# A change to a kernel

A Trainium2 kernel in Tile for eight cores. Each change is traced through the code before it is run; then its result is given, and at the end why.

## The inputs

From the reference program:

~~~python
kernel_name = 'mk_adj_resnorm_d2_adj_r2_e39ee8'
~~~

The reference program's inputs, by name, type and shape, before any split over the cores:

~~~text
x: bfloat16 [4096, 128]
adj: bfloat16 [4096, 4096]
L0_gnn_d_list: bfloat16 [3, 4096]
L0_gnn_weight: bfloat16 [128, 128]
L0_gnn_filt: bfloat16 [3, 4096]
L0_gnn_bias: bfloat16 [128]
L1_gnn_W_in: bfloat16 [128, 128]
L1_gnn_W_out: bfloat16 [128, 128]
~~~

## The kernel

This version passes the check below.

~~~python
from contextlib import ExitStack
import concourse.bass as bass
from concourse import mybir
from concourse.replica_groups import get_cc_xor_peer_info
from concourse.masks import make_identity
F32 = mybir.dt.float32
BF = mybir.dt.bfloat16
ACTF = mybir.ActivationFunctionType
ALU = mybir.AluOpType
AX = mybir.AxisListType
ET = mybir.EngineType
GROUPS = [list(range(8))]
EPS = 1e-5
def input_shard_spec():
    return {}
def kernel(tc, ins, outs):
    nc = tc.nc
    x, adj = ins["x"], ins["adj"]
    w0, wi, wo = ins["L0_gnn_weight"], ins["L1_gnn_W_in"], ins["L1_gnn_W_out"]
    dl, fl, bias = ins["L0_gnn_d_list"], ins["L0_gnn_filt"], ins["L0_gnn_bias"]
    out = outs[0]
    adj_own = adj.rearrange("(q c b a e) j -> c q b a e j", q=4, c=8, b=2, a=32, e=2)
    x_own = x.rearrange("(q c b a e) f -> c q a b (e f)", q=4, c=8, b=2, a=32, e=2)
    x_all = x.rearrange("(q w a e) f -> q a w (e f)", q=4, w=16, a=32, e=2)
    dl_own = dl.rearrange("r (q c s) -> c (r q) s", q=4, c=8)
    fl_own = fl.rearrange("r (q c s) -> c (r q) s", q=4, c=8)
    out_v = out.rearrange("(q c b a e) f -> b q a c (e f)", q=4, c=8, b=2, a=32, e=2)
    with (
        tc.sbuf_pool(name="sb", bufs=1) as sb,
        tc.sbuf_pool(name="tmp", bufs=3) as tmp,
        tc.psum_pool(name="ps", bufs=1) as ps,
    ):
        def bank(n, shape=(128, 512), dt=F32):
            return ps.tile(list(shape), dt, name=f"bank{n}", tag=f"bank{n}")
        L = [
            [(j0, sb.tile([128, 4, n], BF, name=f"L{k}_{j0}")) for j0, n in cols]
            for k, cols in enumerate([((0, 512), (512, 512))] * 4)
        ]
        fill = sb.tile([128, 512], BF, name="fill")
        AT = sb.tile([128, 16, 16, 32], F32, name="AT")
        AN = [[sb.tile([128, 2, 512], BF, name=f"AN{u}_{b}") for b in range(2)] for u in range(8)]
        AU = [sb.tile([128, 16, 2, 64, 2], BF, name=f"AU{v}") for v in range(4)]
        X = sb.tile([128, 16, 258], BF, name="X")
        XO = sb.tile([128, 4, 128], BF, name="XO")
        Tm = [sb.tile([128, 128], BF, name=f"Tm{k}") for k in range(4)]
        Tall = [sb.tile([128, 8, 128], BF, name=f"Tall{k}") for k in range(4)]
        X1b = [sb.tile([128, 130], BF, name=f"X1b{k}") for k in range(4)]
        X1T = [sb.tile([128, 2, 128], BF, name=f"X1T{h}") for h in range(2)]
        Ym = [sb.tile([128, 2, 128], BF, name=f"Ym{h}") for h in range(2)]
        Yall = [sb.tile([128, 8, 2, 128], BF, name=f"Yall{h}") for h in range(2)]
        Qp = [sb.tile([128, 8, 128], BF, name=f"Qp{q}") for q in range(4)]
        Qall = [sb.tile([128, 8, 128], BF, name=f"Qall{q}") for q in range(4)]
        QT = sb.tile([128, 2, 4, 2, 32], BF, name="QT")
        W0 = sb.tile([128, 128], BF, name="W0")
        WI = sb.tile([128, 128], BF, name="WI")
        WO = sb.tile([128, 130], BF, name="WO")
        wo_in = sb.tile([128, 128], BF, name="wo_in")
        shift = sb.tile([128, 128], BF, name="shift")
        BI = sb.tile([1, 128], BF, name="BI")
        last_row = sb.tile([128, 1], F32, name="last_row")
        ones1 = sb.tile([1, 128], BF, name="ones1")
        ones12 = sb.tile([12, 1], F32, name="ones12")
        ident = sb.tile([128, 128], BF, name="ident")
        D = sb.tile([12, 128], BF, name="D")
        FL = sb.tile([12, 128], BF, name="FL")
        V = sb.tile([12, 128], F32, name="V")
        V2 = sb.tile([12, 2, 2, 4, 32], F32, name="V2")
        M4 = sb.tile([12, 4], F32, name="M4")
        S = sb.tile([128, 4], F32, name="S")
        G = [sb.tile([128, 256], BF, name=f"G{h}") for h in range(2)]
        RD = [sb.tile([128, 320], BF, name=f"RD{k}") for k in range(4)]
        kd = sb.tile([128, 128], BF, name="kd")
        SU = [sb.tile([128, 128], F32, name=f"SU{v}") for v in range(3)]
        eps = sb.tile([128, 1], F32, name="eps")
        dmy = sb.tile([128, 1], F32, name="dmy")
        dg = sb.tile([128, 4, 2], F32, name="dg")
        rowdeg = sb.tile([128, 4], F32, name="rowdeg")
        rdu = sb.tile([128, 4], F32, name="rdu")
        scale = [sb.tile([128, 1], F32, name=f"scale{v}") for v in range(4)]
        FU = [sb.tile([128, 128], BF, name=f"FU{v}") for v in range(4)]
        FA_all = sb.tile([128, 8, 2, 128], BF, name="FA_all")
        FB_all = [sb.tile([64, 8, 2, 128], BF, name=f"FB_all{b}") for b in range(2)]
        epsu = sb.tile([128, 4], F32, name="epsu")
        ATb = AT[:].rearrange("p w k c -> p w (k c)").bitcast(BF).rearrange("p w (i e) -> p w e i", e=2)
        def safe_deg(dst, deg):
            n = deg.shape[-1]
            z = tmp.tile([128, n], F32, name=f"z{n}")
            nc.vector.tensor_scalar(out=z[:], in0=deg, scalar1=0.0, scalar2=None, op0=ALU.is_le)
            nc.vector.scalar_tensor_tensor(out=dst, in0=deg, scalar=0.0, in1=z[:], op0=ALU.max, op1=ALU.add)
        def layernorm(srcs, dsts, eps_of, on_act, before_act=None):
            n = len(srcs)
            st = [tmp.tile([128, 6], F32, name=f"st{m}") for m in range(n)]
            mv = [tmp.tile([128, 2], F32, name=f"mv{m}") for m in range(n)]
            sd = [tmp.tile([128, 1], F32, name=f"sd{m}") for m in range(n)]
            rs = [tmp.tile([128, 1], F32, name=f"rs{m}") for m in range(n)]
            nm = tmp.tile([128, 1], F32, name="nm")
            for m in range(n):
                nc.vector.bn_stats(out=st[m][:], in_=srcs[m])
                nc.vector.bn_aggr(out=mv[m][:], in_=st[m][:])
                nc.scalar.activation(out=sd[m][:], in_=mv[m][:, 1:2], func=ACTF.Sqrt, bias=eps_of[m])
            for m in range(n):
                nc.vector.reciprocal(out=rs[m][:], in_=sd[m][:])
                if m in on_act:
                    nc.vector.scalar_tensor_tensor(
                        out=nm[:], in0=mv[m][:, 0:1], scalar=-1.0, in1=rs[m][:], op0=ALU.mult, op1=ALU.mult
                    )
                    if before_act:
                        before_act()
                    nc.scalar.activation(
                        out=dsts[m], in_=srcs[m], func=ACTF.Identity, scale=rs[m][:], bias=nm[:]
                    )
                else:
                    nc.vector.tensor_scalar(
                        out=dsts[m],
                        in0=srcs[m],
                        scalar1=mv[m][:, 0:1],
                        scalar2=rs[m][:],
                        op0=ALU.subtract,
                        op1=ALU.mult,
                    )
        with ExitStack() as stack:
            stack.enter_context(
                tc.manual_schedule(engines={ET.PE, ET.DVE, ET.Activation, ET.SP, ET.Pool})
            )
            nc.vector.memset(X[:, :, 0:1], 1.0)
            nc.vector.memset(X[:, :, 257:258], 1.0)
            nc.vector.memset(eps[:], EPS)
            for q in range(2):
                nc.scalar.dma_start(out=X[32 * q : 32 * q + 32, :, 1:257], in_=x_all[q])
            nc.gpsimd.memset(fill[:], 0.0)
            for t in (FA_all, *FB_all):
                nc.vector.memset(t[:], 0.0)
            cc = stack.enter_context(
                tc.collective(
                    replica_groups=GROUPS,
                    shared_outs=[t[:] for t in (*Tall, *Yall, *Qall, FA_all, *FB_all)],
                    sems=14,
                )
            )
            sems = cc.sems
            n_sent = [0]
            def send(dst, src, **pattern):
                sem = sems[n_sent[0]]
                n_sent[0] += 1
                inc = cc.remote_dma_broadcast_einops(dst[:], src, remote_sem=sem, **pattern)
                cc.wait_inc(sem, inc, acquire=[dst[:]])
            def keep_warm(n, b, cols=512):
                junk = bank(b)
                for _ in range(n):
                    nc.tensor.matmul(junk[:, 0:cols], lhsT=fill[:, 0:128], rhs=fill[:, 0:cols], start=True, stop=True)
            def to_rank0(arm, r):
                chip = arm.logical - arm.logical % 8
                return get_cc_xor_peer_info(chip + r, r, node_id_4=arm.node_id_4)
            def gather(parts):
                mine = sems[n_sent[0] : n_sent[0] + len(parts)]
                n_sent[0] += len(parts)
                for arm in tc.SwitchCoreId([ET.Pool]):
                    me = arm.logical % 8
                    peer = to_rank0(arm, me)
                    for (dst, moves), sem in zip(parts, mine):
                        for to, src in moves(me):
                            cc.remote_dma(
                                to,
                                src,
                                remote_sem=sem,
                                pid=peer.peer_pid,
                                routing_id=peer.peer_routing_id,
                                dma_engine_mask=peer.peer_dma_mask,
                            )
                    if me == 0:
                        inc = sum(to_rank0(arm, r).peer_dma_mask.bit_count() for r in range(8))
                        for (dst, moves), sem in zip(parts, mine):
                            cc.wait_inc(sem, inc * len(moves(0)), acquire=[dst[:]])
            pid_s = nc.sync.partition_id()
            nc.sync.dma_start(out=D[:], in_=dl_own[bass.ds(pid_s, 1)].rearrange("o r s -> (o r) s"))
            nc.sync.dma_start(out=FL[:], in_=fl_own[bass.ds(pid_s, 1)].rearrange("o r s -> (o r) s"))
            def load_cols(k):
                for g, (j0, tile) in enumerate(L[k]):
                    n = tile.shape[-1]
                    for q in range(4):
                        nc.sync.dma_start(
                            out=tile[32 * q : 32 * q + 32, :, :],
                            in_=adj_own[bass.ds(pid_s, 1), :, k // 2, :, k % 2, 1024 * q + j0 : 1024 * q + j0 + n].rearrange(
                                "o q a j -> a (o q) j"
                            ),
                        )
                    if k == 0 and g == 0:
                        for q in (2, 3):
                            nc.sync.dma_start(out=X[32 * q : 32 * q + 32, :, 1:257], in_=x_all[q])
            load_cols(0)
            nc.scalar.activation(out=dmy[:], in_=eps[:], func=ACTF.Sqrt, bias=eps[:])
            for k in (1, 2, 3):
                load_cols(k)
            def load_rows(u, b):
                nc.sync.dma_start(
                    out=AN[u][b][:],
                    in_=adj_own[bass.ds(pid_s, 1), :, b, :, :, 512 * u : 512 * u + 512].rearrange(
                        "o q a e j -> (o q) a e j"
                    ),
                )
            for u in range(4):
                load_rows(u, 0)
            make_identity(nc, ident[:])
            pid_g = nc.gpsimd.partition_id()
            nc.gpsimd.dma_start(out=BI[:], in_=bias[:].unsqueeze(0))
            nc.gpsimd.tensor_copy(
                out=XO[:].rearrange("p (b e) f -> p b (e f)", b=2), in_=X[:, bass.ds(2 * pid_g, 2), 1:257]
            )
            nc.vector.memset(ones1[:], 1.0)
            for k in range(4):
                nc.vector.memset(RD[k][:], 0.0)
            nc.vector.memset(ones12[:], 1.0)
            for k in range(4):
                nc.vector.memset(X1b[k][:, 0:1], 1.0)
            nc.vector.tensor_reduce(
                out=M4[:], in_=ident[0:12, 0:12].rearrange("p (r q) -> p q r", r=3), axis=AX.X, op=ALU.add
            )
            keep_warm(12, 4)
            keep_warm(4, 4)
            ups = [None, None]
            n_mm = [0, 0]
            def pass2(k, lo, hi, cores=range(8)):
                h = lo // 256
                if ups[h] is None:
                    ups[h] = bank(2 + 2 * h, (128, 256))
                for c in cores:
                    nc.tensor.matmul(
                        ups[h][:, lo - 256 * h : hi - 256 * h],
                        lhsT=Tall[k][:, c, :],
                        rhs=ATb[:, 2 * c + k // 2, k % 2, lo:hi],
                        start=(n_mm[h] == 0),
                        stop=(k == 3 and c == 7),
                        skip_group_check=True,
                    )
                    n_mm[h] += 1
            def pass1(k, acc, w0, w1):
                for w in range(w0, w1):
                    for e in range(2):
                        nc.tensor.matmul(
                            acc[:, e : e + 129],
                            lhsT=ATb[:, w, e, 128 * k : 128 * k + 128],
                            rhs=X[:, w, 129 * e : 129 * e + 129],
                            skip_group_check=True,
                            start=(w == 0 and e == 0),
                            stop=(w == 15 and e == 1),
                        )
            def col_slice(k, j0):
                at, tile = [t for t in L[k] if t[0] <= j0][-1]
                return tile[:, :, j0 - at : j0 - at + 256]
            def row_scale_inputs():
                nc.vector.tensor_tensor(out=V[:], in0=D[:], in1=D[:], op=ALU.mult)
                nc.vector.tensor_tensor(out=V[:], in0=V[:], in1=FL[:], op=ALU.mult)
                for q in range(4):
                    nc.vector.tensor_scalar(
                        out=V2[:, :, :, q, :],
                        in0=V[:].rearrange("p (b a e) -> p b e a", b=2, e=2),
                        scalar1=M4[:, q : q + 1],
                        scalar2=None,
                        op0=ALU.mult,
                    )
            def row_scale():
                sps = bank(2, (128, 4))
                for k in range(4):
                    nc.tensor.matmul(
                        sps[:, k : k + 1],
                        lhsT=V2[:, k // 2, k % 2].rearrange("p q a -> p (q a)"),
                        rhs=ones12[:],
                        start=True,
                        stop=True,
                    )
                nc.scalar.copy(out=S[:], in_=sps[:])
            def regroup(v, part):
                h, b = v // 2, v % 2
                ws = slice(8 * part, 8 * part + 8)
                nc.vector.tensor_copy(
                    out=AU[v][:, ws].rearrange("p w k i e -> p w k (i e)"),
                    in_=AT[:, ws, 8 * b : 8 * b + 8, :]
                    .rearrange("p w (k v h) c -> p w k v (h c)", k=2, v=2)[:, :, :, h, :]
                    .bitcast(BF),
                )
            acc = None
            zps = [bank(n, (128, 128)) for n in (3, 5, 6, 7)]
            for k in range(4):
                for wq in range(4):
                    nc.vector.transpose(
                        out=AT[:, 4 * wq : 4 * wq + 4, 4 * k : 4 * k + 4, :].rearrange("p w k c -> p k w c"),
                        in_=col_slice(k, 256 * wq)
                        .bitcast(F32)
                        .rearrange("p q (w a) -> p q w a", a=32),
                    )
                    if k == 0 and wq == 1:
                        row_scale_inputs()
                if k in (1, 2):
                    for part in range(2):
                        regroup(2 * k - 2, part)
                acc = bank(k % 2)
                if k == 0:
                    pass1(k, acc, 0, 8)
                    keep_warm(1, 4)
                    row_scale()
                    for m in range(4):
                        nc.tensor.matmul(zps[m][:], lhsT=ident[:], rhs=XO[:, m, :], start=True, stop=False)
                    pass1(k, acc, 8, 16)
                elif k == 1:
                    pass1(k, acc, 0, 8)
                    keep_warm(1, 4, 256)
                    pass1(k, acc, 8, 16)
                elif k == 2:
                    pass2(0, 0, 256)
                    pass1(k, acc, 0, 8)
                    pass2(0, 256, 384, range(4))
                    pass1(k, acc, 8, 12)
                    pass2(1, 0, 256, range(2))
                    pass1(k, acc, 12, 16)
                else:
                    pass2(0, 256, 384, range(4, 8))
                    pass2(1, 0, 256, range(2, 8))
                    pass2(1, 256, 384, range(4))
                    pass1(k, acc, 0, 8)
                    pass2(1, 256, 384, range(4, 6))
                    pass1(k, acc, 8, 12)
                    pass1(k, acc, 12, 16)
                if k == 0:
                    for m in range(4):
                        nc.tensor.matmul(zps[m][:], lhsT=ones1[:], rhs=BI[:], start=False, stop=False)
                nc.scalar.activation(out=Tm[k][:], in_=acc[:, 1:129], func=ACTF.Copy, scale=S[:, k : k + 1])
                send(Tall[k], Tm[k][:], repeat="R p f -> S p R f")
                nc.scalar.copy(out=dg[:, k, :], in_=acc[:, 0:258].rearrange("p (t s) -> p s t", s=129)[:, 0, :])
            nc.gpsimd.dma_start(out=WI[:], in_=wi[:, :])
            regroup(1, 0)
            nc.vector.tensor_copy(out=AN[0][1][:, 0, 0:1], in_=AU[1][:, 0, 0, 0, 0:1])
            for u, b in [(u, 1) for u in range(4)] + [(u, b) for b in range(2) for u in range(4, 8)]:
                load_rows(u, b)
                if (u, b) == (0, 1):
                    nc.sync.dma_start(out=W0[:], in_=w0[:, :])
            nc.sync.dma_start(out=wo_in[:], in_=wo[:, :])
            pass2(1, 256, 384, range(6, 8))
            pass2(0, 384, 512)
            pass2(2, 0, 256)
            pass2(1, 384, 512, range(5))
            pass2(3, 0, 256)
            def evac_update(h):
                nc.scalar.copy(out=G[h][:], in_=ups[h][:])
            def add_update(h):
                for m in range(2):
                    nc.tensor.matmul(
                        zps[2 * h + m][:], lhsT=G[h][:, 128 * m : 128 * m + 128], rhs=W0[:], start=False, stop=True
                    )
            def x1(h, before_act=None):
                layernorm(
                    [zps[2 * h + m][:] for m in range(2)], [X1b[2 * h + m][:, 1:129] for m in range(2)], [eps[:]] * 2, (1,), before_act
                )
            for v, part in ((1, 1), (3, 0), (3, 1)):
                regroup(v, part)
            nc.vector.tensor_copy(out=last_row[:], in_=ident[:, 127:128])
            nc.vector.memset(shift[:, 0:1], 0.0)
            nc.vector.tensor_scalar(
                out=shift[:, 1:128], in0=ident[:, 0:127], scalar1=last_row[:], scalar2=None, op0=ALU.subtract
            )
            evac_update(0)
            pass2(1, 384, 512, range(5, 8))
            pass2(2, 256, 512, range(3))
            add_update(0)
            pass2(2, 256, 512, range(3, 8))
            pass2(3, 256, 512)
            x1(0, lambda: evac_update(1))
            U = {}
            unit_bank = (0, 1, 2, 5, 4, 6, 0, 1)
            def p3out(us, ks):
                for k in ks:
                    for u in us:
                        if k == 0:
                            U[u] = bank(unit_bank[u])
                        nc.tensor.matmul(
                            U[u][:],
                            lhsT=X1b[k][:, 0:128],
                            rhs=AN[u][k // 2][:, k % 2, :].rearrange(
                                "p (c a e) -> p c e a", a=32, e=2
                            ),
                            start=(k == 0),
                            stop=(k == 3),
                        )
            def p3out_send(q):
                for m in range(2):
                    (nc.vector.tensor_copy if m and q < 3 else nc.scalar.copy)(
                        out=Qp[q][:, 4 * m : 4 * m + 4, :], in_=U[2 * q + m][:].rearrange("p (c j) -> p c j", c=4)
                    )
                send(Qall[q], Qp[q][:], rearrange="R p S f -> S p R f")
            def y_transpose(h):
                tp = bank(3 + 4 * h, (128, 2, 128), BF)
                for m in range(2):
                    nc.tensor.transpose(tp[:, m, :], X1b[2 * h + m][:, 1:129], ident[:])
                (nc.vector.tensor_copy if h else nc.scalar.copy)(out=X1T[h][:], in_=tp[:])
            def y_mul(h):
                yp = bank(3 + 4 * h, (128, 2, 128))
                for m in range(2):
                    nc.tensor.matmul(yp[:, m, :], lhsT=X1T[h][:, m, :], rhs=WI[:], start=True, stop=True)
                (nc.vector.tensor_copy if h else nc.scalar.copy)(out=Ym[h][:], in_=yp[:])
            def y_send(h):
                send(Yall[h], Ym[h][:], repeat="R p k f -> S p R k f")
            def qsum(q):
                t4 = tmp.tile([128, 4, 128], BF, name="t4")
                t2 = tmp.tile([128, 2, 128], BF, name="t2")
                nc.vector.tensor_tensor(out=t4[:], in0=Qall[q][:, 0:4], in1=Qall[q][:, 4:8], op=ALU.add)
                nc.vector.tensor_tensor(out=t2[:], in0=t4[:, 0:2], in1=t4[:, 2:4], op=ALU.add)
                nc.vector.tensor_tensor(
                    out=QT[:, q // 2, :, q % 2, :],
                    in0=t2[:, 0].rearrange("p (k a) -> p k a", a=32),
                    in1=t2[:, 1].rearrange("p (k a) -> p k a", a=32),
                    op=ALU.add,
                )
            p3out((0, 1), (0,))
            add_update(1)
            x1(1)
            dgs = tmp.tile([128, 4], F32, name="dgs")
            nc.vector.tensor_reduce(out=dgs[:], in_=dg[:], axis=AX.X, op=ALU.add)
            safe_deg(rowdeg[:], dgs[:])
            for h in range(2):
                for e in range(2):
                    nc.sync.dma_start(
                        out=rdu[64 * e : 64 * e + 64, 2 * h : 2 * h + 2],
                        in_=rowdeg[64 * h : 64 * h + 64].rearrange("p (b e) -> p e b", e=2)[:, e, :],
                    )
            for k in range(4):
                nc.vector.tensor_scalar(
                    out=RD[k][:, 64:320].rearrange("p (u v) -> p u v", u=2)[:, :, 0:64],
                    in0=ident[:].rearrange("p (u v) -> p u v", u=2),
                    scalar1=rowdeg[:, k : k + 1],
                    scalar2=None,
                    op0=ALU.mult,
                )
            p3out((2, 3), (0,))
            p3out((0, 1, 2, 3), (1,))
            y_transpose(0)
            p3out((0, 1, 2, 3), (2,))
            y_mul(0)
            y_transpose(1)
            p3out((0, 1), (3,))
            p3out_send(0)
            y_send(0)
            p3out((2, 3), (3,))
            p3out_send(1)
            y_mul(1)
            p3out((4, 5), (0,))
            y_send(1)
            p3out((6, 7), (0,))
            p3out((4, 5, 6, 7), (1,))
            qsum(0)
            nc.gpsimd.tensor_copy(out=WO[:, 128:129], in_=ident[:, 0:1])
            for u in range(4, 8):
                p3out((u,), (2, 3))
                if u % 2:
                    p3out_send(u // 2)
            accs = [None] * 4
            ops = [None] * 4
            n_in = [0] * 4
            def x1_part(v):
                accs[v] = bank((2, 5, 3, 7)[v], (128, 128))
                for e in range(2):
                    c0 = 64 + 128 * (v // 2) - 64 * e
                    nc.tensor.matmul(
                        accs[v][:],
                        lhsT=RD[2 * (v % 2) + e][:, c0 : c0 + 128],
                        rhs=X1b[2 * (v % 2) + e][:, 1:129],
                        start=(e == 0),
                        stop=False,
                        skip_group_check=True,
                    )
            def p3in(v, k2s):
                for k2 in k2s:
                    for c in range(8):
                        n_in[v] += 1
                        nc.tensor.matmul(
                            accs[v][:],
                            lhsT=AU[v][:].rearrange("p w k i e -> p w e (k i)")[:, 2 * c + k2 // 2, k2 % 2, :],
                            rhs=Yall[k2 // 2][:, c, k2 % 2, :],
                            start=False,
                            stop=(n_in[v] == 32),
                            skip_group_check=True,
                        )
            def part_out(v):
                ops[v] = bank((4, 6, 0, 1)[v], (128, 129))
                nc.tensor.matmul(
                    ops[v][:],
                    lhsT=QT[:, v // 2, 2 * (v % 2) : 2 * (v % 2) + 2].rearrange("f e s a -> f (e s a)"),
                    rhs=WO[:, 0:129],
                    start=True,
                    stop=True,
                )
            def degree_scale(vs):
                z, g, r = ([tmp.tile([128, 1], F32, name=f"c{n}{v % 2}") for v in vs] for n in "zgr")
                for i, v in enumerate(vs):
                    nc.vector.tensor_scalar(
                        out=z[i][:], in0=ops[v][:, 128:129], scalar1=0.0, scalar2=None, op0=ALU.is_le
                    )
                for i, v in enumerate(vs):
                    nc.vector.scalar_tensor_tensor(
                        out=g[i][:], in0=ops[v][:, 128:129], scalar=0.0, in1=z[i][:], op0=ALU.max, op1=ALU.add
                    )
                for i, v in enumerate(vs):
                    nc.vector.reciprocal(out=r[i][:], in_=g[i][:])
                for i, v in enumerate(vs):
                    nc.vector.tensor_tensor(out=scale[v][:], in0=rdu[:, v : v + 1], in1=r[i][:], op=ALU.mult)
            def out_scaled(v):
                nc.scalar.activation(
                    out=SU[v][:] if v < 3 else kd[:], in_=ops[v][:, 0:128], func=ACTF.Copy, scale=scale[v][:]
                )
            def out_sum(v):
                nc.vector.tensor_tensor(out=SU[v][:], in0=accs[v][:], in1=SU[v][:], op=ALU.add)
            ln = {}
            def src(v):
                return SU[v][:] if v < 3 else accs[v][:]
            def ln_stats(v):
                st = tmp.tile([128, 6], F32, name="fst")
                mv = tmp.tile([128, 2], F32, name="fmv")
                sd = tmp.tile([128, 1], F32, name="fsd")
                rs = tmp.tile([128, 1], F32, name="frs")
                ln[v] = st, mv, sd, rs
                nc.vector.bn_stats(out=st[:], in_=src(v))
            def ln_sd(v):
                st, mv, sd, rs = ln[v]
                nc.vector.bn_aggr(out=mv[:], in_=st[:])
                nc.scalar.activation(out=sd[:], in_=mv[:, 1:2], func=ACTF.Sqrt, bias=epsu[:, v : v + 1])
            def ln_recip(v):
                st, mv, sd, rs = ln[v]
                nc.vector.reciprocal(out=rs[:], in_=sd[:])
            def ln_apply(v, on_act):
                st, mv, sd, rs = ln[v]
                if on_act:
                    nm = tmp.tile([128, 1], F32, name="fnm")
                    nc.vector.scalar_tensor_tensor(
                        out=nm[:], in0=mv[:, 0:1], scalar=-1.0, in1=rs[:], op0=ALU.mult, op1=ALU.mult
                    )
                    nc.scalar.activation(out=FU[v][:], in_=src(v), func=ACTF.Identity, scale=rs[:], bias=nm[:])
                else:
                    nc.vector.tensor_scalar(
                        out=FU[v][:], in0=src(v), scalar1=mv[:, 0:1], scalar2=rs[:], op0=ALU.subtract, op1=ALU.mult
                    )
            qsum(1)
            nc.vector.scalar_tensor_tensor(
                out=epsu[:], in0=rdu[:], scalar=EPS, in1=rdu[:], op0=ALU.mult, op1=ALU.mult
            )
            wps = bank(7, (128, 128))
            nc.tensor.matmul(wps[:], lhsT=shift[:], rhs=wo_in[:], start=True, stop=True)
            nc.scalar.copy(out=WO[:, 0:128], in_=wps[:])
            x1_part(0)
            p3in(0, (0, 1))
            x1_part(1)
            p3in(1, (0, 1))
            qsum(2)
            part_out(0)
            part_out(1)
            p3in(0, (2, 3))
            degree_scale((0, 1))
            out_scaled(0)
            out_scaled(1)
            p3in(1, (2, 3))
            qsum(3)
            x1_part(2)
            p3in(2, (0, 1))
            out_sum(0)
            ln_stats(0)
            part_out(2)
            part_out(3)
            p3in(2, (2, 3))
            out_sum(1)
            ln_sd(0)
            ln_stats(1)
            degree_scale((2, 3))
            ln_sd(1)
            out_scaled(2)
            out_scaled(3)
            ln_recip(0)
            ln_recip(1)
            ln_apply(0, False)
            ln_apply(1, False)
            x1_part(3)
            p3in(3, (0, 1, 2))
            nc.tensor.matmul(accs[3][:], lhsT=ident[:], rhs=kd[:], start=False, stop=False, skip_group_check=True)
            p3in(3, (3,))
            out_sum(2)
            ln_stats(2)
            ln_sd(2)
            ln_recip(2)
            ln_apply(2, False)
            ln_stats(3)
            ln_sd(3)
            ln_recip(3)
            ln_apply(3, False)
            def early_moves(me):
                return [
                    (FA_all[64 * b : 64 * b + 64, me, e, :], FU[b][64 * e : 64 * e + 64, :])
                    for b in range(2)
                    for e in range(2)
                ]
            def unit_moves(b):
                return lambda me: [(FB_all[b][:, me, e, :], FU[2 + b][64 * e : 64 * e + 64, :]) for e in range(2)]
            gather([(FA_all, early_moves)])
            gather([(FB_all[b], unit_moves(b)) for b in range(2)])
            moves = [(b, q, FA_all[64 * b + 32 * q : 64 * b + 32 * q + 32]) for b in range(2) for q in range(2)]
            moves += [(b, 2 + q, FB_all[b][32 * q : 32 * q + 32]) for b in range(2) for q in range(2)]
            for n, (b, q, rows) in enumerate(moves):
                (nc.scalar if n > 3 and n % 2 else nc.sync).dma_start(
                    out=out_v[b, q], in_=rows.rearrange("p c e f -> p c (e f)")
                )
~~~

## The check

Each version is built for the chip and then run in the instruction-level simulator with its race detector on. The run must end, and the outputs must be finite and agree with the reference within bounds. A version can fail by a data race, a semaphore race, a deadlock, NaN or inf, wrong values, a read of memory that it has not written, or a refusal by the build. The simulator fills memory that was never written with NaN and refuses most reads of bytes that still belong to an earlier tile. Tile gives a tile its slot at its first write; tiles of one tag take their slots in the order in which the code first writes them, while other ready work may be reordered; a deadlock over slots is found when the kernel is built.

## Change 1, to the kernel above

~~~diff
--- before.py
+++ after.py
@@ -520,10 +520,9 @@
             def ln_sd(v):
                 st, mv, sd, rs = ln[v]
                 nc.vector.bn_aggr(out=mv[:], in_=st[:])
-                nc.scalar.activation(out=sd[:], in_=mv[:, 1:2], func=ACTF.Sqrt, bias=epsu[:, v : v + 1])
-            def ln_recip(v):
-                st, mv, sd, rs = ln[v]
-                nc.vector.reciprocal(out=rs[:], in_=sd[:])
+                nc.gpsimd.tensor_scalar(
+                    out=rs[:], in0=mv[:, 1:2], scalar1=epsu[:, v : v + 1], scalar2=-0.5, op0=ALU.add, op1=ALU.pow
+                )
             def ln_apply(v, on_act):
                 st, mv, sd, rs = ln[v]
                 if on_act:
@@ -545,57 +544,54 @@
             nc.scalar.copy(out=WO[:, 0:128], in_=wps[:])
             x1_part(0)
             p3in(0, (0, 1))
+            part_out(0)
+            part_out(1)
+            degree_scale((0, 1))
+            out_scaled(0)
+            out_scaled(1)
             x1_part(1)
             p3in(1, (0, 1))
             qsum(2)
-            part_out(0)
-            part_out(1)
             p3in(0, (2, 3))
-            degree_scale((0, 1))
-            out_scaled(0)
-            out_scaled(1)
+            out_sum(0)
+            ln_stats(0)
+            ln_sd(0)
             p3in(1, (2, 3))
-            qsum(3)
             x1_part(2)
             p3in(2, (0, 1))
-            out_sum(0)
-            ln_stats(0)
-            part_out(2)
-            part_out(3)
+            out_sum(1)
+            ln_stats(1)
+            ln_apply(0, False)
+            ln_sd(1)
+            qsum(3)
+            ln_apply(1, False)
             p3in(2, (2, 3))
-            out_sum(1)
-            ln_sd(0)
-            ln_stats(1)
-            degree_scale((2, 3))
-            ln_sd(1)
-            out_scaled(2)
-            out_scaled(3)
-            ln_recip(0)
-            ln_recip(1)
-            ln_apply(0, False)
-            ln_apply(1, False)
-            x1_part(3)
-            p3in(3, (0, 1, 2))
-            nc.tensor.matmul(accs[3][:], lhsT=ident[:], rhs=kd[:], start=False, stop=False, skip_group_check=True)
-            p3in(3, (3,))
-            out_sum(2)
-            ln_stats(2)
-            ln_sd(2)
-            ln_recip(2)
-            ln_apply(2, False)
-            ln_stats(3)
-            ln_sd(3)
-            ln_recip(3)
-            ln_apply(3, False)
             def early_moves(me):
                 return [
                     (FA_all[64 * b : 64 * b + 64, me, e, :], FU[b][64 * e : 64 * e + 64, :])
                     for b in range(2)
                     for e in range(2)
                 ]
+            gather([(FA_all, early_moves)])
+            x1_part(3)
+            p3in(3, (0, 1))
+            part_out(2)
+            part_out(3)
+            degree_scale((2, 3))
+            out_scaled(2)
+            out_scaled(3)
+            p3in(3, (2,))
+            nc.tensor.matmul(accs[3][:], lhsT=ident[:], rhs=kd[:], start=False, stop=False, skip_group_check=True)
+            p3in(3, (3,))
+            out_sum(2)
+            ln_stats(2)
+            ln_sd(2)
+            ln_apply(2, False)
+            ln_stats(3)
+            ln_sd(3)
+            ln_apply(3, False)
             def unit_moves(b):
                 return lambda me: [(FB_all[b][:, me, e, :], FU[2 + b][64 * e : 64 * e + 64, :]) for e in range(2)]
-            gather([(FA_all, early_moves)])
             gather([(FB_all[b], unit_moves(b)) for b in range(2)])
             moves = [(b, q, FA_all[64 * b + 32 * q : 64 * b + 32 * q + 32]) for b in range(2) for q in range(2)]
             moves += [(b, 2 + q, FB_all[b][32 * q : 32 * q + 32]) for b in range(2) for q in range(2)]
~~~

### Trace

1. Hunks, in order.
 - `ln_sd`: the ScalarE `Sqrt` into `sd` becomes a GpSimd `tensor_scalar` (add `epsu`, pow -0.5) into `rs`. `ln_recip` is deleted; tag `fsd` is still requested but never written.
 - Main sequence: `part_out(0)`/`part_out(1)` (banks 4, 6), `degree_scale((0, 1))` and `out_scaled` move ahead of `x1_part(1)` and `qsum(2)`. `out_sum`, `ln_*` and `qsum(3)` are reordered. `part_out(2)`/`(3)` (banks 0, 1) move after `x1_part(3)`.
 - `gather([(FA_all, early_moves)])` moves ahead of units 2 and 3. The FB gather stays last.

2. New operands. `in0=mv[:, 1:2]` and `scalar1=epsu[:, v : v + 1]` are fp32 [128,1] SBUF tiles, `rs` is an fp32 SBUF tile, and -0.5 is an immediate. The Trainium skill (PSUM page) bars GpSimd from PSUM; no PSUM operand is present. The Trainium skill does not say whether the Pool core accepts `pow`, so a small build risk remains. Arithmetic: (var + epsu)^-0.5 equals the former reciprocal of sqrt(var + epsu). `epsu` is EPS·rdu², and `rdu` comes from `safe_deg`, which turns a nonpositive degree into 1, so the base is positive for a nonnegative variance. No NaN follows.

3. Names. Does anything still read `sd` or call `ln_recip`? `ln_apply` unpacks `sd` without reading it, and every `ln_recip(...)` call is in the removed lines. `rs` for each v is written by `ln_sd(v)` before `ln_apply(v)`: 0: `ln_sd(0)`, later `ln_apply(0)`; 1: `ln_sd(1)`, `qsum(3)`, `ln_apply(1)`; 2 and 3 adjacent. `fsd` takes no slot, because a slot comes with the first write.

4. The engine crossing `bn_aggr` (DVE) → pow (Pool) → `ln_apply` (DVE). `mv` and `rs` are pool tiles, so Tile sees both read-after-write edges and emits semaphores. The stale same-engine and cross-core Q7 hazards do not arise: Pool's producer is DVE, and the reader of `rs` is DVE behind a wait.

5. Slots in `tmp`, three per tag. `fst`, `fmv`, `frs` are taken by v = 0, 1, 2 in that order; v = 3 reuses v = 0's slot. The last reader of slot 0 is `ln_apply(0)`, which precedes `ln_stats(3)` on the DVE queue, so no slot cycle. `cz0`/`cz1` and their fellows are used twice each. `t4`/`t2` are used four times, and the fourth, `qsum(3)`, follows all readers of the first.

6. Does the earlier `part_out(0)` read unwritten `QT`? It reads `QT[:, 0, 0:2]`, and `part_out(1)` reads `QT[:, 0, 2:4]`. `qsum(0)` writes `QT[:, 0, :, 0, :]` and `qsum(1)` writes `QT[:, 0, :, 1, :]`; both precede in the code. `WO[:, 0:128]` is written by `nc.scalar.copy(out=WO[:, 0:128], in_=wps[:])` just above, and column 128 by the earlier Pool copy. All bytes are written. `part_out(2)`/`(3)` read `QT[:, 1]`, from `qsum(2)` and `qsum(3)`, which now both stand earlier.

7. Banks. `ops[0]` takes bank 4 after `U[4]`, `ops[1]` bank 6 after `U[5]`; both were evacuated by `p3out_send(2)`. `ops[2]` and `ops[3]` take banks 0 and 1 after `U[6]`, `U[7]`, evacuated by `p3out_send(3)`. `accs[0..3]` use 2, 5, 3, 7, and bank 7 held `wps`, read by the ScalarE copy before. Live sets never share a bank, so a `start=True` in `part_out` cannot clear an open `accs` group. `degree_scale` on DVE and `out_scaled` on ScalarE read the same bank, but `out_scaled(v)` needs `scale[v]`, produced after every PSUM read of that `degree_scale`.

8. Accumulation of `accs[3]`: `x1_part(3)` starts, `p3in(3, (0, 1))` counts to 16, `(2,)` to 24, the `kd` matmul adds, `(3,)` ends at 32 with stop. `kd` is written by `out_scaled(3)` before that matmul. `accs[0]`: 16 then 32 before `out_sum(0)`; `accs[1]` and `accs[2]` the same before theirs.

9. Could the in-order queues deadlock? PE at `part_out(0)` needs DVE's `qsum(1)` and ACT's `WO` copy, both ahead of DVE's `degree_scale((0, 1))`. DVE there needs only `part_out(0)`/`(1)`. `qsum(2)` follows, and PE's `x1_part(1)` and `p3in(1, (0, 1))` do not need it. DVE's `out_sum(0)` waits for `p3in(0, (2, 3))`, which needs `Yall[1]`, and for `SU[0]` from ACT. `ln_apply(0)` waits on Pool's pow, whose input `bn_aggr` is earlier on DVE. At the end, PE's `kd` matmul waits for ACT, which waits for DVE's `degree_scale((2, 3))`, which waits for `part_out(3)`, earlier on PE. DVE's preceding `ln_apply(1)` needs Pool only. No cycle.

10. The moved gather. `early_moves` reads `FU[0]` and `FU[1]`, written by `ln_apply(0)` and `ln_apply(1)` just above. Semaphore numbering: ten sends take 0–9, FA takes 10, FB 11 and 12, in the old order and under 14. Core 0's Pool may block in `cc.wait_inc` until all eight cores send; `ln_sd(2)` and `ln_sd(3)` now sit behind it on Pool. Does any peer need core 0's later work to send FA? A peer's FA depends on `Tall`, `Yall` and `Qall`, all sent before on every core, so the wait ends and only costs time.

11. Does work on Pool after the core switch upset its counts, as only core 0 has the extra wait? Already the final `dma_start` on SP and ACT waited for Pool work past two switches. The internals of `SwitchCoreId` are not printed, so a Pool compute instruction between two switches is a residual unknown. `FA_all` has no local writer after the early memset, and its reader is the final DMA behind the acquire.

12. Weighing: no certain fault appears. Riskiest new access is Pool's pow result read by `ln_apply`, closed by the tracked tile `rs` written in `out=rs[:]` before each `ln_apply`. Second is Pool work queued behind core 0's gather wait, closed by FA depending only on earlier sends. The residual risk is a refusal of `pow` on Pool or trouble around the switch. The forecast is a pass.

Verdict before the run: it passes the check (chance of passing: 82 in 100).

### Result

The version was refused by the build.

~~~text
AssertionError: tensor_scalar on nc.gpsimd: op0=add and op1=pow must each be one of bypass, add, subtract, mult, max, min, is_equal, is_gt, is_ge, is_le, is_lt, the Pool engine's TENSOR_SCALAR op set (neuron-cc: NCC_IXCG966 "Instruction engine check failed (Pool)"; a bit-vector op pair is a Vector-engine-only form there, NCC_IBIR766). not_equal and the bit-vector ops run on nc.vector.tensor_scalar; divide, pow, mod and abs_max on neither engine's tensor_scalar
~~~

## Trying a fix

The message refuses one GpSimd `tensor_scalar` with `op0=add` and `op1=pow`: `add` is in the Pool engine's listed set and `pow` is not. That is the call the change put into `ln_sd`. Step 2 of the trace named this as a small build risk but did not settle it. Moving the call to `nc.vector` does not help, because the message says that `pow` is on neither engine's `tensor_scalar`. No other printed line uses `pow`, `divide`, `mod` or `abs_max`, and this was the only GpSimd `tensor_scalar`. A repair has to write `rs` = 1/sqrt(var + epsu) with supported instructions. The ScalarE `Sqrt` into `sd`, followed by the VectorE reciprocal, does that. Placing both in `ln_sd` keeps the removal of `ln_recip`, its call sites, the new order and the early gather.

~~~diff
--- before.py
+++ after.py
@@ -521,7 +521,6 @@
                 st, mv, sd, rs = ln[v]
                 nc.vector.bn_aggr(out=mv[:], in_=st[:])
-                nc.gpsimd.tensor_scalar(
-                    out=rs[:], in0=mv[:, 1:2], scalar1=epsu[:, v : v + 1], scalar2=-0.5, op0=ALU.add, op1=ALU.pow
-                )
+                nc.scalar.activation(out=sd[:], in_=mv[:, 1:2], func=ACTF.Sqrt, bias=epsu[:, v : v + 1])
+                nc.vector.reciprocal(out=rs[:], in_=sd[:])
             def ln_apply(v, on_act):
                 st, mv, sd, rs = ln[v]
~~~

Both instructions stood in the passing kernel with the same operands, so the build accepts them. `sd` is written before the reciprocal, and `rs` before each `ln_apply`. Tag `fsd` has three slots; the fourth write waits only for `reciprocal` of unit 0, far earlier. All waits point back in code order, so no cycle forms. Pool compute between the two switches is gone. The moved gather remains the main risk, since the build never reached a run. Chance of passing: 88 in 100.

The patched version passed the check.

The run confirms that the build accepts the `Sqrt` and `reciprocal` pair and that the moved gather passes with it; the patched version was not run on a chip. The patch cures the fault. It gives up the move to Pool: `qsum(3)` now stands behind the `reciprocal` in `ln_sd(1)`, which waits for ScalarE. A separate `reciprocal` just before each `ln_apply` would be another place.

## Why change 1 failed

The rule is the build's: each op of a `tensor_scalar` has to be one that the issuing engine offers, and one accepted op does not carry the other. The operands in SBUF play no part in the refusal. Before the change these lines were safe because the inverse root was split into a ScalarE `Sqrt` activation and a VectorE `reciprocal`, and no printed line issued a `tensor_scalar` on GpSimd.

On a chip. The build refuses this version, so no program exists and nothing reaches a chip.

The trace in hindsight. Step 2 had the line in view and passed on with "a small build risk remains"; step 12 listed it again as residual. The op was new on that engine, and the gap weighed little in an 82. The code offered a hint only: no other printed line uses `ALU.pow`, and the kernel built its inverse root in two instructions on other engines.

Step 10 says that core 0's Pool may block in `cc.wait_inc`, with `ln_sd(2)` and `ln_sd(3)` behind it. That is false: `wait_inc` by default executes nothing and holds no engine; core 0's later reads and writes of `FA_all` wait for the count. Step 11's "extra wait" on core 0, and the second risk in step 12, fall with it. The doubt in step 11 about Pool compute between two switches was not tested, as the patched version has none there. Step 1 puts the moved gather ahead of units 2 and 3; for unit 2 that holds only from `part_out(2)` on, since `x1_part(2)` and both of its `p3in` calls stand before the gather.

The recounts hold: ten sends take 0–9, FA 10, FB 11 and 12, and `p3in(3, ...)` ends at 32.

To carry over. When a change moves arithmetic to `nc.gpsimd.tensor_scalar`, check each of `op0` and `op1` against the Pool op set, as well as where the operands live; by the message, `pow` is on neither engine's `tensor_scalar`.
